# A change to a kernel

A Trainium2 kernel in raw Bass. Each change is traced through the code before it is run; then its result is given, and at the end why.

## The inputs

From the reference program:

~~~python
kernel_name = 'mk_sandwich_d1_jaxref_r8_b0f2b5'
~~~

The reference program's inputs, by name, type and shape:

~~~text
L0_attn_x: float32 [8, 256, 256]
L0_attn_Wq: float32 [256, 256]
L0_attn_Wk: float32 [256, 64]
L0_attn_Wv: float32 [256, 64]
L0_attn_Wo: float32 [256, 256]
L0_attn_b_out: float32 [256]
L0_ffn_w_router: float32 [8, 256]
L0_ffn_wg: float32 [8, 640, 256]
L0_ffn_wu: float32 [8, 640, 256]
L0_ffn_wd: float32 [8, 256, 640]
L0_ffn_sg: float32 [2, 640, 256]
L0_ffn_su: float32 [2, 640, 256]
L0_ffn_sd: float32 [2, 256, 640]
~~~

## The kernel

This version passes the check below. Parts that the changes do not touch are left out, as marked.

~~~python
from contextlib import ExitStack
import concourse.bass as bass
from concourse import mybir
F32 = mybir.dt.float32
F32R = mybir.dt.float32r
BF16 = mybir.dt.bfloat16
U32 = mybir.dt.uint32
ALU = mybir.AluOpType
ACT = mybir.ActivationFunctionType
AXX = mybir.AxisListType.X
P = 128
NB = 8
NT = 16
NG = 8
# ... lines 15 to 27 left out
LAST = len(CHUNKS)
CHUNKS += [(NK + 1, c % IC, 1) for c in range(DENSE)]
NC = len(CHUNKS)
AHEAD = 20000
PIECES = ((0, 2), (2, 4), (4, 5))
# ... lines 33 to 57 stand in the diff
PICK = {3: [(0, 0)], 4: [(0, 1)], 5: [(0, 2), (0, 3), (0, 4)], 6: [(0, 5), (0, 6)], 7: [(0, 7), (0, 8)], 8: [(0, 9), (1, 0), (1,
        1)], 9: [(1, 2), (1, 3), (1, 4), (1, 5), (1, 6), (1, 7), (1, 8), (1, 9)]}
CHOOSE = {9: [0], 10: [1, 2, 3, 4, 5, 6, 7, 8], 12: [9, 10, 11, 12], 13: [13, 14], 14: [15], 15: [16, 17, 18, 19],
# ... lines 61 to 73 left out
def splits():
    at, first = [0], {}
# ... lines 76 to 80 left out
    for q in range(1, NK + 2):
        for m in range(IC):
            use = first.get((q, m), LAST + m)
# ... lines 84 to 91 left out
                w = LAST - IC + m
            c = max(c, w, user(q - 2, m) + 1 if q > 1 else 0)
            out.setdefault(c, []).append((q, m))
# ... lines 95 to 103 stand in the diff
            for stages, lag in (((FRONT0, FRONT1)[b] if b < 2 else FRONT, LAGS[b] if b < 2 else LAG), (BACK, 16)):
                for what, at in stages.items():
                    for T in range(2):
                        if n == max(32 * b + at + lag * T, 4 * START):
                            out.append((what, 2 * b + T))
# ... lines 109 to 124 stand in the diff
                out.extend(("lates", k) for k in firsts)
            if o == "w" and 0 <= n - 2 < 64:
                out.append(("weigh", n - 2))
            if o == "W" and 0 <= n - 2 < 64 and n % 2:
# ... lines 129 to 156 left out
            if o[0] == "s":
                sides(4 * n + int(o[1]))
    for n in range(START, JOIN):
# ... lines 160 to 165 stand in the diff
    for c in range(NC + 4):
        if c < len(TAILS):
            first = JOIN + sum(TAILS[:c])
# ... lines 169 to 214 left out
        elif c == NC + 1:
            for t in range(4):
                out.append(("last", LAST4 + t))
                if t:
                    out.append(("scale", LAST4 + t - 1))
# ... lines 220 to 229 stand in the diff
            wide = max(pair.get(b + m, 0) for m in range(n))
            for m in range(n):
                ring.remove(b + m)
                ring.append(b + m)
            if n == 2:
                lates[s[1]] = (b, count[b], count[b + 1], wide)
                pair[b] = pair[b + 1] = s[1] + 1
            else:
# ... lines 238 to 243 stand in the diff
                count[b + m] += 1
                use["up", s[1], m] = (b + m, count[b + m])
        elif s[0] == "up":
# ... lines 247 to 249 left out
        elif s[0] in ("rank", "token", "xt", "cross"):
# ... lines 251 to 261 left out
        self.eng, self.known = eng, {}
    def wait_ge(self, sem, value):
        if value > self.known.get(sem, 0):
            self.eng.wait_ge(sem, value)
            self.known[sem] = value
def build(nc, x, xt, wqkv, wo, bout, wr, wsh, wa, wb, wc, rope, cf32, cbf, crf, out):
    ctx = ExitStack()
    with ctx:
        def sem(name):
            return ctx.enter_context(nc.semaphore(name))
        def sb(name, shape, dt, stack=ctx):
            return stack.enter_context(nc.sbuf_tensor(name, shape, dt))
        PS = ctx.enter_context(nc.psum_tensor("PS", [P, 4096], F32))
        def bank(b, lo=0, hi=512):
            return PS[:, 512 * b + lo:512 * b + hi]
        X1 = sb("X1", [P, NT, 256], F32)
        first = ExitStack()
        XT = sb("XT", [P, 2, NT * P], F32, first)
# ... lines 280 to 283 left out
        BN = sb("BN", [P, 51, 6], F32)
        MV = sb("MV", [P, 51, 2], F32)
        VE = sb("VE", [P, 48], F32)
        RS = sb("RS", [P, 48], F32)
# ... lines 288 to 300 left out
        WRF = sb("WRF", [P, 16], F32)
        WRX = sb("WRX", [P, 2, 2, 8], F32R)
        behind = ExitStack()
# ... lines 304 to 309 stand in the diff
        BR = sb("BR", [1, 2, 256], F32, behind)
        B3 = sb("B3", [P, 256], BF16, behind)
        ones3 = sb("ones3", [P, 128], BF16, behind)
        EW = sb("EW", [P, NT, 2 * NE], F32, behind)
# ... lines 314 to 317 left out
        def ab(name, shape, dt):
            return sb(name, shape, dt, att)
        QC = ab("QC", [P, 2, 32, 64], BF16)
        KC = ab("KC", [P, 2, NG, 2, 64], BF16)
# ... lines 322 to 345 stand in the diff
        SS = sb("SS", [P, 2, 512], F32)
        HF = sb("HF", [P, 2, 512], F32)
        HH = sb("HH", [P, 4, 512], F32R)
        HL = sb("HL", [P, 4, 512], F32R)
        ACC = sb("ACC", [P, NT, 256], F32)
        early = ExitStack()
# ... lines 352 to 356 left out
        late = ExitStack()
# ... lines 358 to 362 left out
        SG = sb("SG", [P, 3, 128], F32)
# ... lines 364 to 391 left out
        full = [sem(f"full{b}") for b in range(8)]
        free = [sem(f"free{b}") for b in range(8)]
        d_x = [sem(f"d_x{b}") for b in range(NB)]
        d_q, d_k = ([sem(f"d_{n}{T}") for T in range(2)] for n in "qk")
        d_nm = [sem(f"d_nm{a}") for a in range(2)]
        d_cf, d_wq, d_rp, d_cb, d_wo, d_bo, d_wr, d_cr, d_out = (
            sem(n) for n in ("d_cf", "d_wq", "d_rp", "d_cb", "d_wo", "d_bo", "d_wr", "d_cr", "d_out"))
        d_raw = [[sem(f"d_raw{r}{k}") for k in range(3)] for r in range(2)]
        d_sh = [sem(f"d_sh{k}") for k in range(3)]
        d_xn, d_xg, d_ys = ([sem(f"{n}{k}") for k in range(2)] for n in ("d_xn", "d_xg", "d_ys"))
        d_yg = [sem(f"d_yg{i}") for i in range(NT)]
        picked = [sem(f"picked{k}") for k in range(2)]
        dn4, l_acc, o_z = sem("dn4"), sem("l_acc"), sem("o_z")
        l_ve, l_nb, l_n = sem("l_ve"), sem("l_nb"), sem("l_n")
        zero, bare = sem("zero"), sem("bare")
        wo_s, wo_c, d_b3 = sem("wo_s"), sem("wo_c"), sem("d_b3")
# ... lines 408 to 421 stand in the diff
        silu, rs_, w_idx, lay = sem("silu"), sem("slots"), sem("w_idx"), sem("lay")
        stages = plan()
# ... lines 424 to 430 stand in the diff
                    QC[:, T, :, :].rearrange("p h (s d) -> p h s d", d=8),
                    KC[:, T, :, :, :].rearrange("p h u (s d) -> p h u s d", d=8))
# ... lines 433 to 444 left out
        def mixed(e, c):
            if 0 <= c:
                b, k = use["up", c, 1] if dense(c) else use["up", c]
                e.wait_ge(free[b], k)
        def lowered(e, c):
            if c >= 0 and narrow(c):
                read(e, ("cross", c))
# ... lines 452 to 458 stand in the diff
                b, k = use[key]
                e.wait_ge(free[b], k)
        def made(e, key):
            if key in use:
                b, k = use[key]
                e.wait_ge(full[b], k)
        block = ctx.enter_context(nc.Block())
        @block.tensor
        def _(eng):
            e = Waits(eng)
            def mm(o, l, r, start, stop=True):
                return eng.matmul(o, l, r, start=start, stop=stop, skip_group_check=True)
            def take(key):
                b, k = use[key]
                e.wait_ge(free[b], k - 1)
                e.wait_ge(n_m, after.get(key, 0))
                return b
            def half_turn(key, src, idn):
                c = take(key)
                for k in range(2):
                    t = eng.transpose(bank(c, 128 * k, 128 * k + 128), src[:, 128 * k:128 * k + 128], idn)
# ... lines 480 to 524 stand in the diff
                turned_in(e, 2 * (k // 8) + 1)
                e.wait_ge(free[c], f0)
# ... lines 527 to 538 stand in the diff
                e.wait_ge(zeroed, 2 * n + 2)
                e.wait_ge(v_1, 2 * b + 2)
                e.wait_ge(bare, 4)
                if m == 0:
                    e.wait_ge(ev, h)
                for kb in range(2):
                    for r in range(4):
                        j, a = r // 2, r % 2
                        at = 1024 + 256 * a + 128 * j if kb else 512 * a + 256 * j
# ... lines 548 to 552 left out
            def up(c):
                q, ic, n = CHUNKS[c]
                hi, lo = WH[q % 2], WL[q % 2]
# ... lines 556 to 558 left out
                if dense(c):
# ... lines 560 to 562 left out
                    for m in range(2):
                        o = bank(take(("up", c, m)))
                        k6 = 0
                        for k in range(2):
                            at = 768 * ic + 256 * k + 128 * m
# ... lines 568 to 587 left out
                else:
                    for m in range(2):
                        o = bank(b, 256 * m, 256 * m + 256)
                        k6 = 0
                        for k in range(2):
                            at = 768 * ic + 256 * k + 128 * m
# ... lines 594 to 605 left out
            def down(c, tiles=None):
                q, ic, n = CHUNKS[c]
                hi, lo = WH[q % 2], WL[q % 2]
                e.wait_ge(h_hi, c + 1)
                lowered(e, c)
                parts = n if narrow(c) else 4 if dense(c) else 2
                for k in range(parts) if tiles is None else tiles:
# ... lines 613 to 615 left out
                    at = 768 * (ic + k) + 512 if narrow(c) else 768 * ic + 512
# ... lines 617 to 644 left out
            def turn_block(k):
# ... lines 646 to 648 left out
                for q in range(n):
                    for h in range(2):
                        at = 128 * n * h + 128 * q
# ... lines 652 to 657 left out
            for s in stages:
                what, i = s[0], s[1]
                if what == "mean":
                    e.wait_ge(zero, 1)
# ... lines 662 to 664 left out
                    for k in range(2):
                        t = mm(bank(c, 0, 384), mean[:, :], WQ[:, k, :], k == 0, k == 1)
                    t.then_inc(full[c], 1)
                elif what == "f_qkv":
                    e.wait_ge(centred, 1)
# ... lines 670 to 677 stand in the diff
                    early(i)
                    idle(s)
                elif what == "late":
                    late(i)
                    idle(s)
# ... lines 683 to 691 stand in the diff
                elif what == "weigh":
                    weigh(i)
# ... lines 694 to 744 left out
        def _(eng):
            e = Waits(eng)
            eng.dma_start(WQ[:, :, :], wqkv.rearrange("(k p) n -> p k n", p=P)).then_inc(d_wq, 16)
            def copy(o, i):
                return eng.activation(o, i, ACT.Copy)
            e.wait_ge(zero, 1)
            copy(YC[:, 0, 0:1], mean[:, 0:1])
            for s in stages:
                what, i = s[0], s[1]
                made_by = {"f_taken": "f_qkv", "turned": "turn",
                           "b_turned": "b_turn", "b_taken": "b_out", "b_high": "b_turn2", "b_kept": "b_route", "xt": "xt"}.get(what)
# ... lines 756 to 772 stand in the diff
                elif what == "k_third":
                    T, r, vb, v, R, Rt, Q, K = parts_of(i)
                    if i < SOON:
                        e.wait_ge(q_2, i + 1)
                        copy(Q[:, :, 3:5, :], Rt[:, 0:32, :].unsqueeze(2).broadcast_to([P, 32, 2, 8])).then_inc(q_3, 1)
                    e.wait_ge(k_2, i + 1)
                    copy(K[:, :, 0, 2:5:2, :], Rt[:, 32:40, :].unsqueeze(2).broadcast_to([P, 8, 2, 8])).then_inc(k_3, 1)
                elif what == "k_twice":
                    T = i % 2
                    e.wait_ge(k_5, i + 1)
                    copy(KC[:, T, :, 1, 0:48], KC[:, T, :, 0, 0:48]).then_inc(k_4, 1)
                elif what == "turned":
# ... lines 785 to 791 stand in the diff
                    eng.activation(PF[:, i % 3, :], PS[:, 0:1536], ACT.Exp, scale=SCALE).then_inc(expd, 1)
                elif what == "weighed":
                    h = i
                    e.wait_ge(pv, 2 * h + 2)
                    made(e, ("back", h - 2))
                    copy(YC[:, h % 2, :], bank(7, 0, 256)).then_inc(ev, 1)
                elif what == "b_turned":
                    made(e, ("b_turn", i))
                    made(e, ("b_out", i - 2))
# ... lines 801 to 812 stand in the diff
                    copy(XH[:, :, 128 * i:128 * i + 128],
                         bank(c, 0, 256).rearrange("p (k t) -> p k t", k=2)).then_inc(c_xh, 1)
                elif what == "b_kept":
                    made(e, ("b_route", i))
                    copy(EW[:, i, :], bank(c, 0, 16)).then_inc(free[c], 1)
# ... lines 818 to 873 left out
        def _(eng):
            e = Waits(eng)
            eng.memset(VZ[:, :, :, :, :], 0.0).then_inc(bare, 1)
            eng.memset(ones3[:, :], 0.0).then_inc(bare, 1)
            eng.memset(B3[:, :], 0.0).then_inc(bare, 1)
            e.wait_ge(bare, 1)
            eng.memset(VZ[:, :, :, :, :].rearrange("p b k a (m x) -> p (b k a m) x", x=48)[:, :, 8:9], 1.0).then_inc(bare, 1)
            e.wait_ge(bare, 2)
            eng.memset(ones3[0:3, :], 1.0).then_inc(bare, 1)
            def normed(o, src, i):
                return eng.tensor_scalar(o, src, MV[:, i, 0:1], RS[:, i:i + 1], ALU.subtract, ALU.mult)
            def rope_part(i):
                T, r, vb, v, R, Rt, Q, K = parts_of(i)
                qk = r[:, 0:320].rearrange("p (h x d) -> p h x d", x=2, d=4)
# ... lines 888 to 906 stand in the diff
                e.wait_ge(q_1, i + 1)
                eng.tensor_tensor(Rt[:, 0:32, :], R[:, 0:32, :], Q[:, :, 0, :], ALU.subtract).then_inc(q_2, 1)
                e.wait_ge(k_1, i + 1)
                eng.tensor_tensor(Rt[:, 32:40, :], R[:, 32:40, :], K[:, :, 0, 1, :], ALU.subtract).then_inc(k_2, 1)
            def third(i):
                T, r, vb, v, R, Rt, Q, K = parts_of(i)
                e.wait_ge(q_2, i + 1)
                if i >= SOON:
                    eng.tensor_copy(Q[:, :, 3:5, :], Rt[:, 0:32, :].unsqueeze(2).broadcast_to([P, 32, 2, 8])).then_inc(q_3, 1)
                e.wait_ge(q_3, i + 1)
                eng.tensor_tensor(Q[:, :, 5, :], Rt[:, 0:32, :], Q[:, :, 3, :], ALU.subtract).then_inc(q_4, 1)
            def fourth(i):
                T, r, vb, v, R, Rt, Q, K = parts_of(i)
                e.wait_ge(k_3, i + 1)
# ... lines 921 to 937 stand in the diff
                src = bank(c, 0, 256).rearrange("p (t h x) -> p t h x", t=2, x=16)
                made(e, ("back", k))
                read(e, ("back", k - 1))
                eng.reciprocal(RC[:, :, :], src[:, :, :, 8]).then_inc(sums, 1)
                made(e, ("b_turn", 2 * b - 3))
                e.wait_ge(sums, k + 1)
                eng.tensor_tensor(CTX[:, b % 2, :, 64 * a:64 * a + 64].rearrange("p t (h d) -> p t h d", d=8), src[:, :, :, 0:8],
                                  RC[:, :, :].unsqueeze(3).broadcast_to([P, 2, 8, 8]), ALU.mult).then_inc(free[c], 1)
            def prepare(k):
                if k < 3:
                    e.wait_ge(d_bo if k == 2 else d_wo, 16)
                    src = BO if k == 2 else WO[:, k, :]
# ... lines 950 to 970 left out
            def pick(part, k):
# ... lines 972 to 974 left out
                sg, s1, s2 = SG[:, 0, w], SG[:, 1, w], SG[:, 2, w]
# ... lines 976 to 1154 left out
            for s in stages:
# ... lines 1156 to 1175 left out
                elif what == "f_fourth":
                    fourth(i)
                elif what == "tops":
# ... lines 1179 to 1193 stand in the diff
                    eng.bn_aggr(MV[:, 32 + i, :], BN[:, 32 + i, :]).then_inc(c_mv, 1)
                elif what == "b_low":
                    c, k = use["b_turn2", i]
                    e.wait_ge(c_xh, i + 1)
                    eng.tensor_tensor(XL[:, :, 128 * i:128 * i + 128], bank(c, 0, 256).rearrange("p (k t) -> p k t", k=2),
                                      XH[:, :, 128 * i:128 * i + 128].bitcast(F32), ALU.subtract).then_inc(free[c], 1)
# ... lines 1200 to 1252 left out
                elif what == "scale":
                    e.wait_ge(o_rs, i + 1)
                    eng.tensor_scalar(VE[:, i:i + 1], MV[:, i, 0:1], RS[:, i:i + 1], -1.0, ALU.mult, ALU.mult).then_inc(l_nb, 1)
                elif what == "finish":
# ... lines 1257 to 1259 left out
                    else:
                        e.wait_ge(l_n, i - LAST4 + 1)
                        eng.tensor_tensor(X1[:, i, :], X1[:, i, :], ACC[:, i, :], ALU.add).then_inc(o_z, 1)
        @block.gpsimd
        def _(eng):
# ... lines 1265 to 1292 stand in the diff
                    e.wait_ge(n_0, m + 1)
                    eng.tensor_tensor(nr, src, nb[:, :, :, 0, :], ALU.subtract).then_inc(n_1, 1)
                elif part == 2:
                    e.wait_ge(n_1, m + 1)
                    eng.tensor_copy(nb[:, :, :, 1, :], nr).then_inc(n_2, 1)
                else:
                    e.wait_ge(n_2, m + 1)
                    eng.tensor_tensor(nb[:, :, :, 2, :], nr, nb[:, :, :, 1, :], ALU.subtract).then_inc(n_3, 1)
            def weights(q, k):
                lo, hi = PIECES[k]
# ... lines 1303 to 1334 left out
            for s in stages:
                what, i = s[0], s[1]
                if what == "exp":
# ... lines 1338 to 1354 stand in the diff
                elif what == "b_dev2":
                    e.wait_ge(c_mv, i + 1)
                    deviation(32 + i, c_ve, c_rs, i)
                    e.wait_ge(c_rs, i + 1)
                    eng.tensor_scalar(BN[:, 16 + i, 1:2], MV[:, 32 + i, 0:1], RS[:, 32 + i:33 + i], -1.0, ALU.mult, ALU.mult).then_inc(c_nb, 1)
# ... lines 1360 to 1386 left out
        def _(eng):
# ... lines 1388 to 1407 left out
            def shared(j, q, k):
                lo, hi = PIECES[k]
                if q:
                    e.wait_ge(w_lo, IC * (NK - 1) + hi)
                eng.dma_start(RAW[raw_of(q)][:, 768 * lo:768 * hi], wsh[j, :, 768 * lo:768 * hi]).then_inc(d_sh[k], 16)
            for s in stages:
                what, i = s[0], s[1]
                if what == "q":
# ... lines 1416 to 1423 stand in the diff
                    e.wait_ge(scored, 16 * (b - 2))
                    eng.dma_start_transpose(KT[:, b % 3, :, 128 * T:128 * T + 128],
                                            KC[:, T, :, :, :].rearrange("p n u d -> p (n u d)")).then_inc(d_k[T], 16)
                    if T and b < NB - 2 and b != 1:
                        load_xt(b + 2)
                        load_x(b + 2)
                elif what == "turned":
# ... lines 1431 to 1438 stand in the diff
                        constants()
                    if SHARED <= i < SHARED + 3:
                        shared(0, 0, i - SHARED)
                elif what == "prepare" and i == 4:
                    e.wait_ge(wo_c, 7)
                    e.wait_ge(bare, 3)
# ... lines 1445 to 1465 left out
def _constants():
# ... lines 1467 to 1479 left out
    cf[:, 433:441] = 256 * np.arange(8)
    cf[:, 441:441 + NK] = np.float32([u + n - 1 for u, n in UNITS]) / 2
    cf[:, 441 + NK:441 + 2 * NK] = np.float32([u + n - 1 for u, n in UNITS])
# ... lines 1483 to 1489 stand in the diff
    return rope, cf, bits(cb), bits(cr)
def kernel(L0_attn_x, L0_attn_Wq, L0_attn_Wk, L0_attn_Wv, L0_attn_Wo, L0_attn_b_out, L0_ffn_w_router,
# ... lines 1492 to 1495 left out
    rope, cf, cb, cr = _constants()
# ... lines 1497 to 1521 left out
    for name, a in data.items():
        a = np.ascontiguousarray(a)
        arrays["in_" + name] = a
        args.append(nc.dram_tensor("in_" + name, a.shape, mybir.dt.from_np(a.dtype), kind="ExternalInput").ap())
    args.append(nc.dram_tensor("out_0", (2048, 256), F32, kind="ExternalOutput").ap())
# ... lines 1527 to 1529 left out
~~~

## The check

Each version is built for the chip and then run in the instruction-level simulator with its race detector on. The run must end, and the outputs must be finite and agree with the reference within bounds. A version can fail by a data race, a semaphore race, a deadlock, NaN or inf, wrong values, a read of memory that it has not written, or a refusal by the build. The simulator fills memory that was never written with NaN and refuses most reads of bytes that still belong to an earlier tile.

## Change 1, to the kernel above

~~~diff
--- before.py
+++ after.py
@@ -33,25 +33,24 @@
 EPS = 1e-5
 LEAD = 7
 START = -24
-LAGS = (8, 12)
+LAGS = (9, 10)
 LAG = 16
 EARLY = 55
 SOON = 16
 SHARED = 8
-WARM = {"mean": (12,), "f_qkv": (0, 0, 0, 34), "early": (14, 5, 4, 3, 3, 3, 3), "late": (6,)}
+SPLIT = 6
+WARM = {"mean": (9,), "f_qkv": (1, 6, 8, 21), "early": (8, 0, 3, 0, 0, 2, 0), "late": (2,)}
 JOIN = 64
 LAST4 = NT - 4
 SCALE = 8 ** -0.5
 NEVER = -1e30
-FRONT = {"f_stats": -96, "f_dev": -93, "f_qkv": -78, "f_taken": -78, "f_rope": -74, "f_first": -69, "f_second": -67, "f_third":
-         -63, "q": -59, "k": -57, "k_first": -68, "k_third": -64, "f_fourth": -62, "k_twice": -61}
-FRONT0 = {"f_stats": -108, "f_dev": -111, "f_qkv": -87, "f_taken": -87, "f_rope": -83, "f_first": -81, "f_second": -80,
-          "f_third": -77, "q": -77, "k": -74, "k_first": -81, "k_third": -80, "f_fourth": -77, "k_twice": -73}
-FRONT1 = {"f_stats": -98, "f_dev": -95, "f_qkv": -77, "f_taken": -78, "f_rope": -78, "f_first": -78, "f_second": -71, "f_third":
-          -68, "q": -60, "k": -59, "k_first": -77, "k_third": -71, "f_fourth": -67, "k_twice": -66}
-BACK = {"b_turn": 46, "b_turned": 45, "b_out": 53, "b_taken": 54, "b_dev": 55, "b_add": 57, "b_stats2": 61, "b_dev2": 63,
-        "b_norm2": 66, "b_turn2": 70, "b_high": 69, "b_low": 68, "b_route": 75, "b_kept": 73}
-ORDER = "x a 2 b d l s1 s0 m0 s2 w m1 v t V m2 m3 s3 T W"
+FRONT = {'f_split': -86, 'f_stats': -91, 'f_dev': -90, 'f_taken': -76, 'f_qkv': -77, 'f_rope': -75, 'f_first': -69, 'f_second': -67, 'f_third': -61, 'q': -59, 'k': -56, 'k_first': -67, 'k_third': -63, 'f_fourth': -61, 'k_twice': -55}
+FRONT0 = {'f_stats': -105, 'f_qkv': -92, 'f_dev': -102, 'f_taken': -91, 'f_rope': -90, 'f_third': -76, 'f_second': -78, 'k_first': -82, 'f_first': -82, 'q': -72, 'k': -69, 'k_twice': -72, 'k_third': -78, 'f_fourth': -74}
+FRONT1 = {'f_dev': -87, 'f_stats': -104, 'f_rope': -77, 'f_first': -73, 'f_qkv': -79, 'f_taken': -78, 'q': -59, 'k_first': -72, 'f_second': -69, 'k': -55, 'f_third': -62, 'k_third': -67, 'f_fourth': -58, 'k_twice': -52}
+BACK = {'b_turned': 47, 'b_turn': 45, 'b_add': 55, 'b_out': 53, 'b_stats2': 59, 'b_norm2': 66, 'b_dev': 53, 'b_dev2': 60, 'b_turn2': 70, 'b_route': 75, 'b_taken': 53, 'b_low': 70, 'b_high': 68, 'b_kept': 75}
+TOPS = (-8, -7, -7, -5, -5, -2, -1)
+WHOLE = (-7, -7, -6, -4, -3, -2, -1)
+ORDER = "a 2 b x d l s1 s0 s2 m0 m1 t w T m2 v W V m3 s3"
 PICKS = ((0, 14), (14, 2))
 TAILS = (3, 2, 1, 2, 2, 3, 1, 1, 3, 3, 1, 2, 1, 3)
 RANK, TOKEN, ROWS0 = 11, 17, 19.0
@@ -95,9 +94,10 @@
     return out
 def plan():
     out = []
-    ahead = {}
+    tops, whole = {}, {}
     for n in range(64):
-        ahead.setdefault(n - min(LEAD, LEAD + n // 2), []).append(n)
+        tops.setdefault(TOPS[n] if n < LEAD else n - LEAD, []).append(n)
+        whole.setdefault(WHOLE[n] if n < LEAD else n - LEAD, []).append(n)
     halves, turns, turned, pairs, divided = [], [], [], [], []
     def sides(n):
         for b in range(NB):
@@ -109,16 +109,16 @@
                             if out[-1] == ("f_dev", 1):
                                 out.append(("mean", 0))
     def step(n):
-        firsts = ahead.get(n, [])
+        parts, firsts = tops.get(n, []), whole.get(n, [])
         for o in ORDER.split():
             if o == "2" and 0 <= n < 64:
                 out.append(("pass2", n))
             if o == "x" and 0 <= n < 64:
                 out.append(("exp", n))
             if o == "a":
-                out.extend(("early", k) for k in firsts)
+                out.extend(("early", k) for k in parts)
             if o == "d":
-                out.extend(("tops", k) for k in firsts)
+                out.extend(("tops", k) for k in parts)
             if o == "b":
                 out.extend(("late", k) for k in firsts)
             if o == "l":
@@ -160,6 +160,8 @@
         step(n)
         if 1 <= n < 8:
             out.append(("prepare", n - 1))
+        if 1 <= n < 3:
+            out.append(("cut", n - 1))
         if EARLY <= n < EARLY + 5:
             out.append(("split", 0, n - EARLY))
     pieces, stats, done = splits(), [], []
@@ -220,10 +222,13 @@
             out.extend((("finish", LAST4), ("finish", LAST4 + 1), ("scale", NT - 1), ("finish", LAST4 + 2), ("finish", NT - 1)))
     return out
 def banks(stages):
+    held = {"f_rope": "f_qkv", "b_add": "b_out"}
     use, after, lates, pair, count, ring, crossed = {}, {}, {}, {}, [0] * 8, [3, 4, 5, 6], 0
+    allowed, kept = (3, 4, 5, 6), []
     for s in stages:
         if s[0] == "ring":
-            ring = list(s[1])
+            allowed = s[1]
+            ring = [b for b in allowed if b not in kept]
         elif s[0] in ("mean", "f_qkv", "early", "late", "turn", "back", "b_turn", "b_out", "b_turn2", "b_route"):
             n = 2 if s[0] == "late" else 1
             b = min((b for b in ring if b + n - 1 in ring), key=lambda b: max(ring.index(b + m) for m in range(n)))
@@ -238,6 +243,14 @@
                 count[b] += 1
                 use[s] = (b, count[b])
                 after[s] = wide
+                if s[0] in held.values():
+                    ring.remove(b)
+                    kept.append(b)
+        elif s[0] in held:
+            b = use[held[s[0]], s[1]][0]
+            kept.remove(b)
+            if b in allowed:
+                ring.append(b)
         elif s[0] == "up" and not DENSE <= s[1] < LAST:
             b = 2 * (s[1] % 2)
             for m in range(2):
@@ -304,6 +317,7 @@
         CTX = sb("CTX", [P, 2, 2, 256], F32, behind)
         CTT = sb("CTT", [P, 2, 256], F32, behind)
         YY = sb("YY", [P, 2, 256], F32, behind)
+        SQ = sb("SQ", [P, 256], F32, behind)
         BO = sb("BO", [P, 256], F32, behind)
         WO = sb("WO", [P, 2, 256], F32, behind)
         BB = sb("BB", [1, 3, 256], BF16, behind)
@@ -322,24 +336,27 @@
         WQ = ab("WQ", [P, 2, 384], F32)
         ROPE = ab("ROPE", [P, 2, 16], F32)
         mean = ab("mean", [P, P], F32)
-        RQ = ab("RQ", [P, 2, 384], F32)
         RA = ab("RA", [P, 2, 320], F32)
         RB = ab("RB", [P, 2, 320], F32)
         RR = ab("RR", [P, 2, 320], F32)
         RT = ab("RT", [P, 2, 320], F32)
-        QT = ab("QT", [P, 3, 16, 256], BF16)
+        QT = ab("QT", [P, 3, 4, 16, 64], BF16)
         KT = ab("KT", [P, 3, NG, 256], BF16)
         VZ = ab("VZ", [P, 4, 2, 4, 96], F32)
         YC = ab("YC", [P, 2, 256], F32)
         RC = ab("RC", [P, 2, 8], F32)
-        NMT = ab("NMT", [48, 2, 256], BF16)
-        NM = ab("NM", [P, 2, 2, 16], F32)
-        NR = ab("NR", [P, 2, 16], F32)
-        NBF = ab("NBF", [P, 2, 48], BF16)
+        NMT = ab("NMT", [24, 2, 512], BF16)
+        NM = ab("NM", [P, 2, 16, 2, 4], F32)
+        NF = ab("NF", [P, 4, 2, 4], F32)
+        NR = ab("NR", [P, 4, 2, 4], F32)
+        NBF = ab("NBF", [P, 4, 24], BF16)
         PF = ab("PF", [P, 3, 1536], F32)
-        CB = ab("CB", [P, 166], BF16)
+        CB = ab("CB", [P, 326], BF16)
+        WQX = ab("WQX", [P, 2, 2, 384], F32R)
+        XTX = ab("XTX", [P, 2, 2, 2, 128], F32R)
         ident = CB[:, 0:128]
-        corner = CB[:, 128:160]
+        twice = CB[:, 128:256]
+        upper = CB[:, 256:320]
         att.close()
         WH = [sb("WH0", [P, 3840], F32R)]
         WL = [sb("WL0", [P, 3840], F32R)]
@@ -408,14 +425,15 @@
         f_st, f_mv, f_ve, f_rs = (sem(n) for n in ("f_st", "f_mv", "f_ve", "f_rs"))
         d_xt = [sem(f"d_xt{b}") for b in range(NB)]
         centred = sem("centred")
-        b_y, b_ve, b_rs, b_x1 = (sem(n) for n in ("b_y", "b_ve", "b_rs", "b_x1"))
+        wq_h, wq_l, xt_h, xt_l = (sem(n) for n in ("wq_h", "wq_l", "xt_h", "xt_l"))
+        b_y, b_ve, b_rs = (sem(n) for n in ("b_y", "b_ve", "b_rs"))
         c_st, c_mv, c_ve, c_rs, c_x2, c_xh, c_nb = (sem(n) for n in ("c_st", "c_mv", "c_ve", "c_rs", "c_x2", "c_xh", "c_nb"))
         o_st, o_mv, o_ve, o_rs, o_n, o_y = (sem(n) for n in ("o_st", "o_mv", "o_ve", "o_rs", "o_n", "o_y"))
         r_a, r_r = sem("r_a"), sem("r_r")
         q_1, q_2, q_3, q_4 = (sem(f"q_{k}") for k in range(1, 5))
         k_1, k_2, k_3, k_4, k_5 = (sem(f"k_{k}") for k in range(1, 6))
         v_1 = sem("v_1")
-        n_0, n_1, n_2, n_3 = (sem(f"n_{k}") for k in range(4))
+        n_0, n_1, n_2, n_3, n_w = (sem(f"n_{k}") for k in (0, 1, 2, 3, "w"))
         right0, top0, laid, n_m, scored, expd, pv, sums, zeroed, ev = (sem(n) for n in ("right0", "top0", "laid", "n_m", "scored", "expd", "pv", "sums", "zeroed", "ev"))
         wrs, w_hi, w_lo, h_hi, h_lo, dn, rt, x_hi, ymix = (
             sem(n) for n in ("wrs", "w_hi", "w_lo", "h_hi", "h_lo", "dn", "rt", "x_hi", "ymix"))
@@ -424,7 +442,7 @@
         use, after, lates = banks(stages)
         def parts_of(i):
             T = i % 2
-            r = RQ[:, T, :]
+            r = bank(use["f_qkv", i][0], 0, 384)
             return (T, r, VZ[:, (i // 2) % 4, T, :, :].rearrange("p a (m x) -> p a m x", x=48), r[:, 320:384].rearrange("p (a m d) -> p a m d", m=2, d=8),
                     RR[:, i % 2, :].rearrange("p (h d) -> p h d", d=8),
                     RT[:, i % 2, :].rearrange("p (h d) -> p h d", d=8),
@@ -452,7 +470,7 @@
             elif c >= 0:
                 e.wait_ge(h_lo, sum(not narrow(k) for k in range(c + 1)))
         def turned_in(e, i):
-            e.wait_ge(d_q[i % 2], 16 * (i // 2 + 1))
+            e.wait_ge(d_q[i % 2], 32 * (i // 2 + 1))
             e.wait_ge(d_k[i % 2], 16 * (i // 2 + 1))
         def read(e, key):
             if key in use:
@@ -480,45 +498,47 @@
                 t.then_inc(full[c], 1)
             def side(n, a, lo, hi):
                 return KT[64 * a:64 * a + 64, n // 8 % 3, n % 8, lo:hi]
+            def pair(n, a, lo, hi):
+                g = n % 8
+                return QT[64 * a:64 * a + 64, n // 8 % 3, lo:hi, 2 * g:2 * g + 2, :]
             def heads(n, a, lo, hi):
-                g = n % 8
-                return QT[64 * a:64 * a + 64, n // 8 % 3, 2 * g:2 * g + 2, lo:hi]
-            def tops(k, c, a):
-                for j in range(2):
-                    at = 256 * j + 128 * a
-                    t = mm(bank(c, at, at + 128), heads(k, a, 0, 128)[:, j, :], side(k, a, 0, 128), False)
-                return t
-            def corners(o):
-                n = o.shape[1]
-                for i in range(4):
-                    own = slice(32 * i, 32 * i + 32)
-                    mm(o[own, :, own], ident[own, own], corner[own, :].unsqueeze(1).broadcast_to([32, n, 32]), True, False)
+                return pair(n, a, lo, hi).rearrange("p i j t -> p j i t")
+            def above(b, at, step, a):
+                own = slice(64 * a, 64 * a + 64)
+                o = PS[:, 512 * b + at:512 * b + at + 2 * step].rearrange("p (i t) -> p i t", i=2)[:, :, 0:64]
+                mm(o, twice[own, :], upper[own, :].unsqueeze(1).broadcast_to([64, 2, 64]), True, False)
+            def block(k, a, i, o):
+                return mm(o, pair(k, a, i, i + 1).rearrange("p i j t -> p (i j t)"), side(k, a, 0, 64 * i + 64), False)
+            def cornered(k, c, a):
+                above(c, 192 * a, 128, a)
+                block(k, a, 0, bank(c, 192 * a, 192 * a + 64))
+                return block(k, a, 1, bank(c, 192 * a + 64, 192 * a + 192))
             def early(k):
-                turned_in(e, 2 * (k // 8))
-                c = take(("early", k))
-                corners(bank(c).rearrange("p (a t) -> p a t", a=4))
                 if k < LEAD:
-                    tops(k, c, 0).then_inc(top0, 1)
+                    turned_in(e, 2 * (k // 8))
+                    c = take(("early", k))
+                    cornered(k, c, 0).then_inc(top0, 1)
                     e.wait_ge(top0, k + 1)
-                    tops(k, c, 1).then_inc(full[c], 1)
+                    cornered(k, c, 1).then_inc(full[c], 1)
             def pass2(n):
                 for a in range(2):
                     e.wait_ge(d_nm[a], 16 * (n // 4 + 1))
                 e.wait_ge(expd, n)
-                o = [bank(a).rearrange("p (j t) -> p j t", j=2) for a in range(2)]
-                v = bank(2).rearrange("p (a j t) -> p a j t", a=2, j=2)
+                o = [bank(a).rearrange("p (j i t) -> p j i t", j=2, i=4) for a in range(2)]
+                v = bank(2).rearrange("p (a j i t) -> p a j i t", a=2, j=2, i=2)
                 k = n + LEAD
-                c = use["early", k][0] if k < 64 else None
-                mm(v[:, 0, :, :], side(n, 0, 128, 256), heads(n, 0, 128, 256), True).then_inc(right0, 1)
-                mm(o[1], side(n, 1, 0, 128), heads(n, 1, 0, 256), True)
+                mm(v[:, 0], side(n, 0, 128, 256), heads(n, 0, 2, 4), True).then_inc(right0, 1)
+                mm(o[1], side(n, 1, 0, 128), heads(n, 1, 0, 4), True)
                 if k < 64:
-                    tops(k, c, 0).then_inc(top0, 1)
-                mm(o[0], side(n, 0, 0, 128), heads(n, 0, 0, 256), True).then_inc(scored, 1)
+                    turned_in(e, 2 * (k // 8))
+                    c = take(("early", k))
+                    cornered(k, c, 0).then_inc(top0, 1)
+                mm(o[0], side(n, 0, 0, 128), heads(n, 0, 0, 4), True).then_inc(scored, 1)
                 e.wait_ge(right0, n + 1)
-                mm(v[:, 1, :, :], side(n, 1, 128, 256), heads(n, 1, 128, 256), False).then_inc(scored, 1)
+                mm(v[:, 1], side(n, 1, 128, 256), heads(n, 1, 2, 4), False).then_inc(scored, 1)
                 if k < 64:
                     e.wait_ge(top0, k + 1)
-                    tops(k, c, 1).then_inc(full[c], 1)
+                    cornered(k, c, 1).then_inc(full[c], 1)
             def late(k):
                 c, f0, f1, m = lates[k]
                 cs = (c, c + 1)
@@ -527,12 +547,11 @@
                 e.wait_ge(free[c + 1], f1)
                 e.wait_ge(n_m, m)
                 for a in range(2):
-                    corners(bank(cs[a]).rearrange("p (j t) -> p j t", j=2)[:, :, 128:256])
-                for j in range(2):
-                    for a in range(2):
-                        t = mm(bank(cs[a], 256 * j, 256 * j + 256), heads(k, a, 128, 256)[:, j, :], side(k, a, 0, 256), False)
-                        if j:
-                            t.then_inc(laid, 1)
+                    above(cs[a], 128, 256, a)
+                for a in range(2):
+                    block(k, a, 2, bank(cs[a], 0, 192))
+                for a in range(2):
+                    block(k, a, 3, bank(cs[a], 192, 448)).then_inc(laid, 1)
             def weigh(n):
                 b, g = n // 8, n % 8
                 h, m = n // 2, n % 2
@@ -670,8 +689,15 @@
                     read(e, ("mean", 0))
                     e.wait_ge(d_xt[i // 2], 16)
                     c = take(s)
-                    for k in range(2):
-                        t = mm(bank(c, 0, 384), XT[:, k, 128 * i:128 * i + 128], WQ[:, k, :], k == 0, k == 1)
+                    if i < SPLIT:
+                        for k in range(2):
+                            t = mm(bank(c, 0, 384), XT[:, k, 128 * i:128 * i + 128], WQ[:, k, :], k == 0, k == 1)
+                    else:
+                        e.wait_ge(wq_l, 2)
+                        e.wait_ge(xt_l, i - SPLIT + 1)
+                        for k in range(2):
+                            for m, (a, w) in enumerate(((0, 0), (0, 1), (1, 0))):
+                                t = mm(bank(c, 0, 384), XTX[:, i % 2, a, k, :], WQX[:, w, k, :], k + m == 0, k == 1 and m == 2)
                     t.then_inc(full[c], 1)
                     idle(s)
                 elif what == "early":
@@ -683,9 +709,9 @@
                 elif what == "turn":
                     e.wait_ge(n_3, i + 1)
                     c = take(s)
-                    o = bank(c, 0, 128).bitcast(BF16)
-                    for T in range(2):
-                        t = eng.transpose(o[0:48, 128 * T:128 * T + 128], NBF[:, T, :], ident)
+                    o = bank(c, 0, 256).bitcast(BF16)
+                    for k in range(4):
+                        t = eng.transpose(o[0:24, 128 * k:128 * k + 128], NBF[:, k, :], ident)
                     t.then_inc(full[c], 1)
                 elif what == "pass2":
                     pass2(i)
@@ -756,17 +782,26 @@
                 if made_by:
                     c, k = use[made_by, i]
                 if what == "f_taken":
+                    T, r, vb, v, R, Rt, Q, K = parts_of(i)
                     made(e, ("f_qkv", i))
                     e.wait_ge(f_rs, i + 1)
-                    e.wait_ge(r_a, i - 1)
-                    e.wait_ge(v_1, i - 1)
-                    eng.activation(RQ[:, i % 2, :], bank(c, 0, 384), ACT.Copy, scale=RS[:, i:i + 1]).then_inc(free[c], 1)
+                    e.wait_ge(pv, 8 * (i // 2 - 3))
+                    e.wait_ge(bare, 1)
+                    eng.activation(vb[:, :, :, 0:8], v, ACT.Copy, scale=RS[:, i:i + 1]).then_inc(v_1, 1)
+                elif what == "cut":
+                    e.wait_ge(centred, 1)
+                    read(e, ("mean", 0))
+                    copy(WQX[:, 0, i, :], WQ[:, i, :]).then_inc(wq_h, 1)
+                elif what == "f_split" and i >= SPLIT:
+                    e.wait_ge(d_xt[i // 2], 16)
+                    made(e, ("f_qkv", i - 2))
+                    copy(XTX[:, i % 2, 0, :, :], XT[:, :, 128 * i:128 * i + 128]).then_inc(xt_h, 1)
                 elif what == "k_first":
                     T, r, vb, v, R, Rt, Q, K = parts_of(i)
                     e.wait_ge(r_r, i + 1)
-                    e.wait_ge(zero, 4)
+                    e.wait_ge(zero, 5)
                     if i < SOON:
-                        e.wait_ge(d_q[T], 16 * (i // 2))
+                        e.wait_ge(d_q[T], 32 * (i // 2))
                         copy(Q[:, :, 0:3, :], R[:, 0:32, :].unsqueeze(2).broadcast_to([P, 32, 3, 8])).then_inc(q_1, 1)
                     e.wait_ge(d_k[T], 16 * (i // 2))
                     copy(K[:, :, 0, 1:6:2, :], R[:, 32:40, :].unsqueeze(2).broadcast_to([P, 8, 3, 8])).then_inc(k_1, 1)
@@ -785,7 +820,7 @@
                     made(e, ("turn", i))
                     for a in range(2):
                         e.wait_ge(d_nm[a], 16 * (i - 1))
-                    copy(NMT[:, i % 2, :], bank(c, 0, 128).bitcast(BF16)[0:48, :]).then_inc(free[c], 1)
+                    copy(NMT[:, i % 2, :], bank(c, 0, 256).bitcast(BF16)[0:24, :]).then_inc(free[c], 1)
                 elif what == "exp":
                     e.wait_ge(scored, 2 * i + 2)
                     e.wait_ge(pv, i - 2)
@@ -801,12 +836,11 @@
                     copy(CTT[:, i % 2, :], bank(c, 0, 256)).then_inc(free[c], 1)
                 elif what == "b_taken":
                     made(e, ("b_out", i))
+                    eng.activation(SQ[:, :], bank(c, 0, 256), ACT.Square, accum_out=BN[:, 16 + i, 0:1]).then_inc(b_y, 1)
+                elif what == "b_norm2":
+                    e.wait_ge(c_nb, i + 1)
                     made(e, ("b_turn2", i - 2))
                     e.wait_ge(d_xn[i % 2], 16 * (i // 2))
-                    copy(YY[:, i % 2, :], bank(c, 0, 256)).then_inc(b_y, 1)
-                    eng.activation(bank(c, 0, 256), bank(c, 0, 256), ACT.Square, accum_out=BN[:, 16 + i, 0:1]).then_inc(free[c], 1)
-                elif what == "b_norm2":
-                    e.wait_ge(c_nb, i + 1)
                     eng.activation(YY[:, i % 2, :], X1[:, i, :], ACT.Identity, bias=BN[:, 16 + i, 1:2], scale=RS[:, 32 + i:33 + i]).then_inc(c_x2, 1)
                 elif what == "b_high":
                     made(e, ("b_turn2", i))
@@ -888,19 +922,26 @@
                 C = ROPE[:, T, 0:8].unsqueeze(1).broadcast_to([P, 40, 8])
                 S = ROPE[:, T, 8:16].unsqueeze(1).broadcast_to([P, 40, 8]).rearrange("p h (x d) -> p h x d", d=4)
                 rb = RB[:, T, :].rearrange("p (h x d) -> p h x d", x=2, d=4)
-                read(e, ("f_qkv", i))
+                a = r[:, 0:320].rearrange("p (h d) -> p h d", d=8)
+                made(e, ("f_qkv", i))
+                e.wait_ge(f_rs, i + 1)
                 e.wait_ge(d_rp, 16)
-                eng.tensor_tensor(RA[:, T, :].rearrange("p (h d) -> p h d", d=8), r[:, 0:320].rearrange("p (h d) -> p h d", d=8), C, ALU.mult)
-                eng.tensor_tensor(rb[:, :, 0, :], qk[:, :, 1, :], S[:, :, 0, :], ALU.mult)
-                eng.tensor_tensor(rb[:, :, 1, :], qk[:, :, 0, :], S[:, :, 1, :], ALU.mult).then_inc(r_a, 1)
+                eng.scalar_tensor_tensor(out=RA[:, T, :].rearrange("p (h d) -> p h d", d=8), in0=a, scalar=RS[:, i:i + 1], in1=C,
+                                         op0=ALU.mult, op1=ALU.mult).then_inc(r_a, 1)
+                eng.scalar_tensor_tensor(out=rb[:, :, 0, :], in0=qk[:, :, 1, :], scalar=RS[:, i:i + 1], in1=S[:, :, 0, :],
+                                         op0=ALU.mult, op1=ALU.mult).then_inc(r_a, 1)
+                e.wait_ge(v_1, i + 1)
+                eng.scalar_tensor_tensor(out=rb[:, :, 1, :], in0=qk[:, :, 0, :], scalar=RS[:, i:i + 1], in1=S[:, :, 1, :],
+                                         op0=ALU.mult, op1=ALU.mult).then_inc(free[use["f_qkv", i][0]], 1)
             def first(i):
                 T, r, vb, v, R, Rt, Q, K = parts_of(i)
-                e.wait_ge(r_a, i + 1)
+                e.wait_ge(r_a, 2 * i + 2)
+                read(e, ("f_qkv", i))
                 eng.tensor_tensor(RR[:, T, :], RA[:, T, :], RB[:, T, :], ALU.add).then_inc(r_r, 1)
                 e.wait_ge(r_r, i + 1)
-                e.wait_ge(zero, 4)
+                e.wait_ge(zero, 5)
                 if i >= SOON:
-                    e.wait_ge(d_q[T], 16 * (i // 2))
+                    e.wait_ge(d_q[T], 32 * (i // 2))
                     eng.tensor_copy(Q[:, :, 0:3, :], R[:, 0:32, :].unsqueeze(2).broadcast_to([P, 32, 3, 8])).then_inc(q_1, 1)
             def second(i):
                 T, r, vb, v, R, Rt, Q, K = parts_of(i)
@@ -921,17 +962,26 @@
                 eng.tensor_tensor(K[:, :, 0, 0, :], Rt[:, 32:40, :], K[:, :, 0, 2, :], ALU.subtract).then_inc(k_5, 1)
             def maxima(k, part):
                 h, q = k // 4 % 2, k % 4
-                o = NM[:, h, part, 4 * q:4 * q + 4]
-                e.wait_ge(n_1, k // 4 - 1)
+                o = NM[:, h, :, :, q].rearrange("p v a -> p a v")
+                e.wait_ge(zero, 2)
+                e.wait_ge(n_w, k // 4 - 1)
                 if part == 0:
                     c = use["early", k][0]
                     made(e, ("early", k))
-                    eng.tensor_reduce(o, bank(c).rearrange("p (h t) -> p h t", t=128), AXX, ALU.max, negate=True).then_inc(free[c], 1)
+                    eng.tensor_reduce(o[:, :, 3:8:2], bank(c, 0, 384).rearrange("p (a v t) -> p a v t", a=2, v=3), AXX, ALU.max,
+                                      negate=True).then_inc(free[c], 1)
                 else:
                     c = lates[k][0]
                     e.wait_ge(laid, 2 * k + 2)
-                    eng.tensor_reduce(o.rearrange("p (j a) -> p a j", a=2), bank(c, 0, 1024).rearrange("p (a j t) -> p a j t", a=2, j=2),
+                    eng.tensor_reduce(o[:, :, 9:16], bank(c, 0, 1024).rearrange("p (a v t) -> p a v t", a=2, v=8)[:, :, 0:7, :],
                                       AXX, ALU.max, negate=True).then_inc(n_m, 1)
+            def whole(m):
+                e.wait_ge(n_m, 4 * m + 4)
+                for k in range(4):
+                    read(e, ("early", 4 * m + k))
+                e.wait_ge(n_1, m)
+                eng.tensor_reduce(NF[:, :, :, :].rearrange("p z a q -> p z (a q)"),
+                                  NM[:, m % 2, :, :, :].rearrange("p (z r) a q -> p z (a q) r", r=4), AXX, ALU.min).then_inc(n_w, 1)
             def divide(k):
                 b, a = k // 4, k % 4
                 c = use["back", k][0]
@@ -1179,15 +1229,19 @@
                     maxima(i, 0)
                 elif what == "lates":
                     maxima(i, 1)
+                elif what == "neg" and s[2] == 0:
+                    whole(i)
                 elif what == "divide":
                     divide(i)
                 elif what == "b_add":
+                    c, k = use["b_out", i]
+                    made(e, ("b_out", i))
+                    e.wait_ge(b_y, i + 1)
                     e.wait_ge(b_rs, i + 1)
-                    e.wait_ge(b_y, i + 1)
-                    eng.scalar_tensor_tensor(out=X1[:, i, :], in0=YY[:, i % 2, :], scalar=RS[:, 16 + i:17 + i], in1=X1[:, i, :],
-                                             op0=ALU.mult, op1=ALU.add).then_inc(b_x1, 1)
+                    eng.scalar_tensor_tensor(out=X1[:, i, :], in0=bank(c, 0, 256), scalar=RS[:, 16 + i:17 + i], in1=X1[:, i, :],
+                                             op0=ALU.mult, op1=ALU.add).then_inc(free[c], 1)
                 elif what == "b_stats2":
-                    e.wait_ge(b_x1, i + 1)
+                    read(e, ("b_out", i))
                     eng.bn_stats(BN[:, 32 + i, :], X1[:, i, :]).then_inc(c_st, 1)
                 elif what == "b_dev2":
                     e.wait_ge(c_st, i + 1)
@@ -1265,28 +1319,27 @@
             e = Waits(eng)
             eng.memset(mean[:, :], 1.0 / 256).then_inc(zero, 1)
             eng.memset(mhalf[:, :], -0.5)
+            eng.memset(NM[:, :, :, :, :], -NEVER).then_inc(zero, 1)
             eng.memset(QC[:, :, :, 48:64], 0.0).then_inc(zero, 1)
             eng.memset(KC[:, :, :, :, 48:64], 0.0).then_inc(zero, 1)
-            e.wait_ge(zero, 3)
+            e.wait_ge(zero, 4)
             eng.memset(KC[:, :, :, :, 48:51], 1.0)
             e.wait_ge(d_cb, 16)
             for T in range(2):
                 own = slice(51 + 3 * T, 54 + 3 * T)
-                eng.tensor_copy(QC[:, T, :, own], CB[:, 160:163].unsqueeze(1).broadcast_to([P, 32, 3]))
-                t = eng.tensor_copy(KC[:, T, :, :, own], CB[:, 163:166].unsqueeze(1).unsqueeze(2).broadcast_to([P, NG, 2, 3]))
+                eng.tensor_copy(QC[:, T, :, own], CB[:, 320:323].unsqueeze(1).broadcast_to([P, 32, 3]))
+                t = eng.tensor_copy(KC[:, T, :, :, own], CB[:, 323:326].unsqueeze(1).unsqueeze(2).broadcast_to([P, NG, 2, 3]))
             t.then_inc(zero, 1)
             def deviation(i, ve, rs, k):
                 eng.tensor_scalar(VE[:, i:i + 1], MV[:, i, 1:2], EPS, None, ALU.add, ALU.bypass).then_inc(ve, 1)
                 e.wait_ge(ve, k + 1)
                 eng.tensor_tensor(RS[:, i:i + 1], VE[:, i:i + 1], mhalf[:, :], ALU.pow).then_inc(rs, 1)
             def neg(m, part):
-                src = NM[:, m % 2, :, :].rearrange("p t (i a) -> p t a i", a=2)
-                nb = NBF[:, :, :].rearrange("p t (a s i) -> p t a s i", a=2, s=3)
-                nr = NR[:, :, :].rearrange("p t (a i) -> p t a i", a=2)
+                src = NF[:, :, :, :]
+                nb = NBF[:, :, :].rearrange("p q (a s z) -> p z a s q", a=2, s=3)
+                nr = NR[:, :, :, :]
                 if part == 0:
-                    for k in range(4):
-                        read(e, ("early", 4 * m + k))
-                    e.wait_ge(n_m, 4 * m + 4)
+                    e.wait_ge(n_w, m + 1)
                     made(e, ("turn", m - 1))
                     eng.tensor_copy(nb[:, :, :, 0, :], src).then_inc(n_0, 1)
                 elif part == 1:
@@ -1338,17 +1391,19 @@
                     causal(i)
                 elif what == "neg":
                     neg(i, s[2])
+                elif what == "cut":
+                    e.wait_ge(wq_h, i + 1)
+                    eng.tensor_tensor(WQX[:, 1, i, :], WQ[:, i, :], WQX[:, 0, i, :].bitcast(F32), ALU.subtract).then_inc(wq_l, 1)
+                elif what == "f_split" and i >= SPLIT:
+                    part = slice(128 * i, 128 * i + 128)
+                    made(e, ("f_qkv", i - 2))
+                    e.wait_ge(xt_h, i - SPLIT + 1)
+                    eng.tensor_tensor(XTX[:, i % 2, 1, :, :], XT[:, :, part], XTX[:, i % 2, 0, :, :].bitcast(F32), ALU.subtract).then_inc(xt_l, 1)
                 elif what == "f_dev":
                     e.wait_ge(f_mv, i + 1)
                     deviation(i, f_ve, f_rs, i)
-                elif what == "f_rope":
-                    T, r, vb, v, R, Rt, Q, K = parts_of(i)
-                    read(e, ("f_qkv", i))
-                    e.wait_ge(pv, 8 * (i // 2 - 3))
-                    e.wait_ge(bare, 1)
-                    eng.tensor_copy(vb[:, :, :, 0:8], v).then_inc(v_1, 1)
                 elif what == "b_dev":
-                    read(e, ("b_out", i))
+                    e.wait_ge(b_y, i + 1)
                     eng.tensor_scalar(VE[:, 16 + i:17 + i], BN[:, 16 + i, 0:1], 1.0 / 256, EPS, ALU.mult, ALU.add).then_inc(b_ve, 1)
                     e.wait_ge(b_ve, i + 1)
                     eng.tensor_tensor(RS[:, 16 + i:17 + i], VE[:, 16 + i:17 + i], mhalf[:, :], ALU.pow).then_inc(b_rs, 1)
@@ -1416,8 +1471,9 @@
                     b, T = i // 2, i % 2
                     e.wait_ge(q_4, i + 1)
                     e.wait_ge(scored, 16 * (b - 2))
-                    eng.dma_start_transpose(QT[:, b % 3, :, 128 * T:128 * T + 128],
-                                            QC[:, T, :, :].rearrange("p h d -> p (h d)")).then_inc(d_q[T], 16)
+                    for k in range(2):
+                        eng.dma_start_transpose(QT[:, b % 3, 2 * T + k, :, :],
+                                                QC[64 * k:64 * k + 64, T, :, :].rearrange("p h d -> p (h d)")).then_inc(d_q[T], 16)
                 elif what == "k":
                     b, T = i // 2, i % 2
                     e.wait_ge(k_4, i + 1)
@@ -1431,8 +1487,8 @@
                     b, h = i // 2, i % 2
                     read(e, ("turn", i))
                     for a in range(2):
-                        eng.dma_start(QT[64 * a + 48:64 * a + 51, b % 3, 8 * h:8 * h + 8, :],
-                                      NMT[24 * a:24 * a + 24, i % 2, :]).then_inc(d_nm[a], 16)
+                        eng.dma_start(QT[64 * a + 48:64 * a + 51, b % 3, :, 8 * h:8 * h + 8, :].rearrange("s i j t -> s i (j t)"),
+                                      NMT[12 * a:12 * a + 12, i % 2, :]).then_inc(d_nm[a], 16)
                     if i == 0:
                         load_xt(3)
                         load_x(3)
@@ -1483,7 +1539,8 @@
     cf[:, 361:425] = 256 * np.tril(np.ones((8, 8)), -1).reshape(1, 64)
     own = np.arange(128)[:, None] // 32
     j = np.arange(1, 4)[None, :]
-    cb = np.concatenate([np.eye(128), np.tile(np.triu(np.full((32, 32), NEVER), 1), (4, 1)), own < j, np.where(own == j, NEVER, 0)], 1)
+    cb = np.concatenate([np.eye(128), np.tile(np.eye(64), (2, 2)), np.tile(np.triu(np.full((64, 64), NEVER), 1), (2, 1)), own < j,
+                         np.where(own == j, NEVER, 0)], 1)
     cr = np.concatenate([np.triu(np.ones((128, 128)), 1), np.ones((128, 128))], 1)
     def bits(a):
         return (np.ascontiguousarray(a.astype(np.float32)).view(np.uint32) >> 16).astype(np.uint16)
~~~

### Trace

1. The hunks, in order.
- Constants: `LAGS`, `SPLIT = 6`, `WARM`, the stage tables, `TOPS`, `WHOLE`, `ORDER`.
- `plan`: `early`/`tops` use `TOPS`, `late`/`lates` use `WHOLE`; new `cut`.
- `banks`: `f_qkv` and `b_out` banks are held until `f_rope` and `b_add`.
- SBUF: `SQ`, `NF`, `WQX`, `XTX` added; `RQ` removed; `QT`, `NMT`, `NM`, `NBF`, `CB` reshaped.
- Semaphores `wq_h/wq_l/xt_h/xt_l/n_w` added, `b_x1` removed; `d_q` counts 32 per tile.
- PE: 64-wide corners, packed scores, split `f_qkv`, four turn transposes.
- ScalarE, VectorE and GpSimd: V scaling, rope from PSUM, `whole`, `cut`, `f_split`, back stage.
- DMA: two Q transposes per tile; `NMT` scatter. Constants widened to 326 columns.

2. Score geometry. `QT` is [P,3,4,16,64]. `block` merges the two heads and 64 queries into 128 stationary columns. For a=0, block 0 fills columns 0..64 and block 1 fills 64..192. `above(c, 0, 128, 0)` selects 0..64 and 128..192, exactly the two diagonals. For a=1 all of it moves by 192 and ends at 384. In `late`, block 2 takes 0..192, block 3 takes 192..448, and the corners lie at 128..192 and 384..448. The wide slice reaches into the next bank, but `[:, :, 0:64]` keeps the access inside. `twice` repeats a 64 identity, so query row t receives `upper[t, key]` for both heads.

3. Accumulation. Does the second `above(..., start=True)` spoil the first half of the early bank? The Trainium skill's PSUM page says `first_mm` clears written-bits of the bank, not data. The a=0 group is finished: a=1 follows `e.wait_ge(top0, k + 1)`. That wait also separates the two row tiles, which must not write one bank together. Columns 64..128 have clear bits and are overwritten. In `late` the row tiles use separate banks. In `pass2`, `right0` separates the two writers of bank 2.

4. Maxima. Three early chunks go to slots 3, 5, 7; seven late chunks go to 9..15. With r=4, z=0 owns slot 3, z=1 owns 5 and 7, z=2 owns 9..11, z=3 owns 12..15. Unused slots are filled by `memset(NM..., -NEVER)`, waited by `zero, 2`, so the minimum of negated maxima is right. `NM` reuse is held by `n_w, k // 4 - 1`; `NF` reuse by `n_1, m`, after the last reader of `NF`. `whole` blocks VectorE on its own `n_m`, so `lates` of 4m+3 must precede `neg` m part 0. `l` stands before `m0` in `ORDER`, and `TOPS` never exceeds `WHOLE`; the append lines for `neg` are left out.

5. Turn and scatter. `NBF` columns are (a s z), 24 per pair of heads. Four transposes give [24,512] bf16, 1 KiB per partition in one bank. `NMT[12*a:12*a+12]` is (s z) by (pair, j, t). The destination is s, i, (8 heads by 64). Head 8h+2q+j at t is column 128q+64j+t, so both sides enumerate 3*4*512 elements alike.

6. Q transposes. `QC[64*k:64*k+64, T]` is 64 by 2048 and becomes 16 blocks of 128 by 64, written to query block 2T+k. Sixty-four partitions and two-byte elements meet the transpose limits, on the issuing queue already used for K. Tile i adds 32 to `d_q[T]`. `turned_in` wants 32*(i//2+1); the QC overwriters want 32*(i//2). For i=0, 2, 14 the first reads 32, 64, 256, always the full count.

7. Split QKV. `cut` runs after steps 1 and 2. `f_qkv` 6 is at side 96-77=19, step 4, and `f_split` 6 at side 10. WQX high comes from ScalarE after `centred`; low from GpSimd after `wq_h`; PE waits `wq_l, 2`. For i=6 `xt_l` must be 1, for i=15 it must be 10. Reuse of `XTX[i % 2]` waits `made(("f_qkv", i - 2))`. Only k=m=0 starts the group; the products are high-high, high-low and low-high. Both operands are F32R.

8. Rope from PSUM. ScalarE reads columns 320..384 of the bank for V; VectorE's first two operations read columns 0..320 with only `made`, `f_rs` and `d_rp` before them. Only the third waits `v_1, i + 1`. So two engines may read one bank with nothing ordering them. No bytes overlap and neither writes PSUM, so no value depends on order. The PSUM page nevertheless reports that read against read collides on the chip. Whether the simulator counts two reads as a bank conflict is not shown; this is an open risk. The release is sound: the third operation follows `v_1` and alone increments `free`, so PE cannot overwrite before either reader ends. `first` waits `r_a, 2*i+2` and that `free`, so RA and both halves of RB are complete.

9. V storage. The copy moved to ScalarE keeps `pv, 8 * (i // 2 - 3)` and `bare, 1`. For block b it stands near step 8b-19, while the needed `weigh` 8b-25 was issued at step 8b-23. That closes without a cycle.

10. Held banks. Allocation removes a bank from `ring` at `f_qkv` or `b_out`; `f_rope` or `b_add` restores it if still allowed. The stage tables put each release two side steps after its allocation. Early allocation (`a`) and the moved `take` in `pass2` (`2`) are adjacent in `ORDER`. A complete ring walk depends on left-out lines of `plan`.

11. Back stage. `b_taken` squares from PSUM into `SQ` and increments `b_y`; `b_dev` and `b_add` wait `b_y`, so here the two bank readers are ordered. `b_add` reads one PSUM input, plus SBUF, and increments `free` once, matching one allocation. `YY` protection moved into `b_norm2` with both of its waits. Reuse of `SQ` by i+1 at side 69 follows `b_norm2` i at 66, which waits `c_nb`, itself after `b_y`.

12. A forward wait: `b_high` (68) stands before `b_turn2` (70) on ScalarE. Order `s1 s0 s2` puts 68 and 70 next to each other, and `b_norm2` at 66 is earlier, so PE's operand does not depend on work behind `b_high`. `k` at -56 against `k_twice` at -55 falls as s0 and s1 of one step, and `s1` comes first.

13. Aliasing. With `RQ` gone, WL0 may reach further into QT slot 0. The last scores from that slot are `pass2(55)`. `split` 0 comes after step 55, where GpSimd's `causal(55)` works on an `exp` that waited `scored, 112`; the wait lines of `causal` and `weights` are left out. Net growth is about 9.4 KiB in `att` plus 1 KiB for `SQ`; the total cannot be formed.

14. The zero counts: mean 1, NM 2, QC 3, KC 4, final copies 5. The visible waits moved to 4 and 5. CB is 128+128+64+3+3=326, with slices 320:323 and 323:326 agreeing.

15. Weighing: shapes, counts and buffer reuse close. The riskiest access is the rope's read of the `f_qkv` bank beside ScalarE's; its lifetime is closed by `e.wait_ge(v_1, i + 1)` before the `free` increment, and only read-against-read remains unordered. A bank-conflict report ranks first among possible faults, then a ring deadlock or lack of space. The forecast is a pass.

Verdict before the run: it passes the check (chance of passing: 73 in 100).

### Result

The version failed with a data race.

~~~text
PsumBankConflict: PSUM bank conflict (core 0): DVE READ(PS) and the earlier Activation READ(PS) both use PSUM bank 4, partitions 0-31, and nothing orders them: the earlier instruction is Activation instruction #3 and engine DVE is only synchronized with Activation instructions through #0.
Prior Instruction I-6178 : ACT Activation wait:S[bare]>=1 out=[dt.float32@VZ_set:[[3072, 128], [48, 8], [1, 8]]] in=[dt.float32@PS_set+2368:[[4096, 128], [1, 64]], 0, dt.float32@RS_set:[[48, 128], [1, 1]], 0] func=ActivationFunctionType.Copy  update:S[v_1]++1
Current Instruction I-7909 : DVE TensorScalarPtr wait:S[d_rp]>=16 out=[dt.float32@RA_set:[[640, 128], [1, 320]]] in=[dt.float32@PS_set+2048:[[4096, 128], [1, 320]], dt.float32@RS_set:[[48, 128], [1, 1]], dt.float32@ROPE_set:[[32, 128], [0, 40], [1, 8]]] op0=AluOpType.mult reverse0=False op1=AluOpType.mult reverse1=False apply_transpose=False is_tensor_scalar_addr=False is_scalar_tensor_tensor=True is_tensor_tensor_scan=False negate_second_output=False  update:S[r_a]++1
~~~

## Trying a fix

Step 8 found it. Bank 4 is `PS_set+2048`: I-6178 is ScalarE's V copy at +2368, Activation #3, and I-7909 is `rope_part`'s first read, with DVE synchronized only through #0. `e.wait_ge(v_1, i + 1)` must precede all three bank reads.

~~~diff
--- before.py
+++ after.py
@@ -927,9 +927,9 @@
                 e.wait_ge(f_rs, i + 1)
                 e.wait_ge(d_rp, 16)
+                e.wait_ge(v_1, i + 1)
                 eng.scalar_tensor_tensor(out=RA[:, T, :].rearrange("p (h d) -> p h d", d=8), in0=a, scalar=RS[:, i:i + 1], in1=C,
                                          op0=ALU.mult, op1=ALU.mult).then_inc(r_a, 1)
                 eng.scalar_tensor_tensor(out=rb[:, :, 0, :], in0=qk[:, :, 1, :], scalar=RS[:, i:i + 1], in1=S[:, :, 0, :],
                                          op0=ALU.mult, op1=ALU.mult).then_inc(r_a, 1)
-                e.wait_ge(v_1, i + 1)
                 eng.scalar_tensor_tensor(out=rb[:, :, 1, :], in0=qk[:, :, 0, :], scalar=RS[:, i:i + 1], in1=S[:, :, 1, :],
                                          op0=ALU.mult, op1=ALU.mult).then_inc(free[use["f_qkv", i][0]], 1)
~~~

ScalarE's copy raises `v_1` on completion, so every rope read of the bank now follows it. The copy waits for nothing that `rope_part(i)` produces, and `f_taken` precedes `f_rope` in all three tables; the same wait already stood before the third operation, so no new cycle arises. Counts and space stay as they are. The risk left is a fault that the early stop hid, in the ring, the aliasing or the left-out lines. Chance of passing: 77 in 100.

The patched version failed with a data race.

~~~text
RaceCondition: Single-core race (core 0)
WRITE(EW) without proper synchronization with prior op READ(QC) that updates d_q0 to 144, but this WRITE only waited on d_q0 >= 128. The prior op is SDMA packets on HWDGE queue of SP (qSPDynamicHW) engines 0,1,2,3,4,5,6,7,8,9,10,11,12,13,14,15 (#57 on engine 0).
Prior Instruction I-11782 :  SP DmaTransposeAnt wait:S[scored]>=32 out=[dt.bfloat16@QT_set+4096:[[12288, 128], [64, 16], [1, 64]]] in=[dt.bfloat16@QC_set:[[4096, 64], [1, 2048]]] tile_src_rows=16 tile_src_cols=128  update:S[d_q0]+=16
Current Instruction I-6410 : ACT Activation wait:S[full6]>=18 out=[dt.float32@EW_set:[[256, 128], [1, 16]]] in=[dt.float32@PS_set+3072:[[4096, 128], [1, 16]], 0, 1, 0] func=ActivationFunctionType.Copy  update:S[free6]++1
~~~

### A second try, on top of the first

The first fault is gone, and one that it hid now shows. `b_kept(0)` (I-6410) writes the start of `EW` while tile 8's first Q transpose (I-11782), which raises `d_q0` to 144, still reads `QC`; ScalarE has waited for only 128. `q` of tile 8 stands at side 128-59=69, `b_kept(0)` at 75, so both tiles are live. They overlap in bytes. The new `SQ` stands before `EW` in `behind` and moves it 1 KiB up; likely the left-out lines close `behind` and place `QC` behind other tiles of nearly its old size. A wait would order one pair only. The repair must restore the layout: the square's unused output goes into columns 256..512 of the held `b_out` bank, whose raw values in 0..256 remain for `b_add`.

~~~diff
--- before.py
+++ after.py
@@ -318,5 +318,4 @@
         CTT = sb("CTT", [P, 2, 256], F32, behind)
         YY = sb("YY", [P, 2, 256], F32, behind)
-        SQ = sb("SQ", [P, 256], F32, behind)
         BO = sb("BO", [P, 256], F32, behind)
         WO = sb("WO", [P, 2, 256], F32, behind)
@@ -837,5 +836,5 @@
                 elif what == "b_taken":
                     made(e, ("b_out", i))
-                    eng.activation(SQ[:, :], bank(c, 0, 256), ACT.Square, accum_out=BN[:, 16 + i, 0:1]).then_inc(b_y, 1)
+                    eng.activation(bank(c, 256, 512), bank(c, 0, 256), ACT.Square, accum_out=BN[:, 16 + i, 0:1]).then_inc(b_y, 1)
                 elif what == "b_norm2":
                     e.wait_ge(c_nb, i + 1)
~~~

Without `SQ`, `behind` has its old size and `EW` its old place, 1 KiB lower. The square's write is fp32 and precedes `b_y`; `b_add` waits `b_y` and alone increments `free`, so neither VectorE nor the next PE owner meets it. Written-bits stay as they are, and semaphore counts do not change. The risk left is the `att` tiles under WL0, and any fault later in the run that this race hid. Chance of passing: 76 in 100.

The patched version passed the check.

The patched version passes; it was not run on a chip. The first patched run no longer reports the bank fault, which the earlier `v_1` wait cures; that wait gives up overlap of the first two rope operations with ScalarE's copy. The last run confirms that the `SQ` hunks together cure the `EW` race; neither was run alone. The change's separate `SQ` tile is given up. How `QC` comes to lie under `EW` stays a guess at left-out lines.

## Why change 1 failed

Two rules decide the case. The first is the PSUM page's: two engines may not access one bank and 32-partition quadrant at the same time, reads against reads and disjoint columns included. Before the change only ScalarE read the `f_qkv` bank; rope and V worked from `RQ` in SBUF.

The second is the DMA page's: only the full completion count shows that a DMA is done. Bytes that a DMA may still be reading must not be overwritten by a compute instruction that no wait orders behind that DMA's completion. For `EW` against `QC` no such wait stood there. That none was needed before the change, because `EW` kept its start off `QC` without the 1 KiB of `SQ` in front of it, is inferred: the version before the change passed, and so did the last patch, but the lines that place `QC` are left out. Both new Q transposes read `QC`, so a complete wait for tile 8 would have been 32*(8//2+1)=160 on `d_q0`. The waits on `d_q` stand before the writes of `QC`; `b_kept` writes another tile and has none of its own, and ScalarE had waited only for 128.

On a chip, overlapping reads raise `PSUM_COLLISION` and mostly return wrong data, by that page's measurements with ScalarE and VectorE reads; this kernel was not run there.

The trace in hindsight. Step 8 found the exact pair and then went wrong: "No bytes overlap and neither writes PSUM, so no value depends on order." The PSUM page it cites says colliding reads mostly get wrong data, disjoint columns of a bank included. Step 15 then ranked this risk first and still forecast a pass.

The second fault was missed. Step 11 checked when `SQ` is reused, and step 13 counted its 1 KiB only toward the space total. Neither asked which tiles behind it in `behind` would move. `EW` is one of them, and it is written while `QC` is in use. The left-out lines hide the overlap itself, but the shift stands in print.

Step 13's "about 9.4 KiB" is slightly off: the printed `att` shapes grow by 9408 bytes per partition, about 9.2 KiB. This has no part in either failure.

To carry over. When a change makes a second engine read a PSUM bank directly, check that a semaphore orders every access of the two engines to that bank and quadrant, reads and disjoint columns included, not only the last access before the release. When it adds a tile in the middle of a stack of tiles, check also which tiles behind it move and whose bytes they then share.
